# A change to a kernel

A Trainium2 kernel in raw Bass. Each change is traced through the code before it is run; then its result is given, and at the end why.

## The inputs

The reference program's inputs, by name, type and shape:

~~~text
x: float32 [32, 128, 128]
ctx_1024: float32 [32, 77, 128]
L0_attn_Wq: float32 [1024, 128]
L0_attn_Wk: float32 [1024, 128]
L0_attn_Wv: float32 [1024, 128]
L0_attn_Wg: float32 [8, 128]
L0_attn_bg: float32 [8]
L0_attn_Wdl: float32 [96, 128]
L0_attn_Lparam: float32 [8, 12]
L0_attn_Wo: float32 [128, 1024]
L0_attn_ln_g: float32 [128]
L0_attn_ln_b: float32 [128]
L0_xattn_Wq: float32 [128, 128]
L0_xattn_bq: float32 [128]
L0_xattn_Wk: float32 [128, 128]
L0_xattn_bk: float32 [128]
L0_xattn_Wv: float32 [128, 128]
L0_xattn_bv: float32 [128]
L0_xattn_Wo: float32 [128, 128]
L0_xattn_bo: float32 [128]
L0_ffn_norm_weight: float32 [128]
L0_ffn_gate_w: float32 [8, 128]
L0_ffn_w1: float32 [8, 256, 128]
L0_ffn_b1: float32 [8, 256]
L0_ffn_w2: float32 [8, 128, 256]
L0_ffn_b2: float32 [8, 128]
L1_attn_Wqkv: float32 [384, 128]
L1_attn_Wout: float32 [128, 128]
L1_attn_Wpos: float32 [16, 4]
L1_attn_coeffs: float32 [4, 101]
L1_xattn_ln_gamma: float32 [128]
L1_xattn_ln_beta: float32 [128]
L1_xattn_w_q: float32 [128, 1024]
L1_xattn_w_kv: float32 [128, 2048]
L1_xattn_w_out: float32 [1024, 128]
L1_xattn_b_out: float32 [128]
L1_xattn_gate: float32 [1]
L1_ffn_router_w: float32 [16, 128]
L1_ffn_gate_up_proj: float32 [16, 128, 256]
L1_ffn_down_proj: float32 [16, 128, 128]
L1_ffn_shared_gate_w: float32 [512, 128]
L1_ffn_shared_up_w: float32 [512, 128]
L1_ffn_shared_down_w: float32 [128, 512]
~~~

## The kernel

This version passes the check below. Parts that the changes do not touch are left out, as marked.

~~~python
from collections import namedtuple
from contextlib import ExitStack
import numpy as np
import concourse.bass as bass
from concourse import mybir
F32 = mybir.dt.float32
BF16 = mybir.dt.bfloat16
U32 = mybir.dt.uint32
I32 = mybir.dt.int32
ALU = mybir.AluOpType
ACT = mybir.ActivationFunctionType
AX = mybir.AxisListType
P = 128
BATCH = 32
T = 128
D = 128
M = 77
G = 4
GROUPS = BATCH // G
GT = G * T
GM = G * M
LN_EPS = 1e-5
RMS_EPS = 1e-6
CREDIT = 1
def at(i, per_group, k):
    if isinstance(i, int):
        return max(i * per_group + k, 0) + CREDIT
    return i * per_group + (k + CREDIT)
def turns(engine, turn):
    with engine.Fori(0, GROUPS - 1) as i:
        turn(i, True)
    turn(GROUPS - 1, False)
class Chain:
    def __init__(self, engine, semaphore, i, per_group):
        self.engine, self.semaphore, self.i, self.per_group, self.links = engine, semaphore, i, per_group, 0
    def link(self, instruction):
        self.links += 1
        instruction.then_inc(self.semaphore, 1)
        self.engine.wait_ge(self.semaphore, at(self.i, self.per_group, self.links))
# ... lines 40 to 46 stand in the diff
        self.nc, self.ctx = nc, ctx
        self.block = None
        self.credited = []
        self.taken, self.cleared, self.used = [], [], []
        self.set_back = ctx.enter_context(nc.semaphore("semaphores_set_back"))
        self.passed = ctx.enter_context(nc.semaphore("set_back_passed"))
        self.x = self.sbuf("x_all", [P, BATCH, D])
        self.ident = self.sbuf("ident", [P, P])
        self.minus_half = self.sbuf("minus_half", [P, G])
        self.eps = {LN_EPS: self.sbuf("ln_eps", [P, G]), RMS_EPS: self.sbuf("rms_eps", [P, G])}
        self.spare = self.sbuf("spare", [P, 1])
        self.bank = ctx.enter_context(nc.psum_tensor("bank", [P, 8, 512], F32))
    def sbuf(self, name, shape, dtype=F32):
        return self.ctx.enter_context(self.nc.sbuf_tensor(name, shape, dtype))
    def wait_set_back(self, engine):
        engine.wait_ge(self.set_back, 1)
        engine.sem_inc(self.passed, 1)
    def semaphore(self, name):
        s = self.ctx.enter_context(self.nc.semaphore(name))
        self.credited.append(s)
        return s
    def plain_semaphore(self, name):
        if self.cleared:
            return self.cleared.pop()
        self.taken.append(self.ctx.enter_context(self.nc.semaphore(name)))
        return self.taken[-1]
    def use_again(self):
        self.used, self.taken = self.taken, []
        self.cleared = self.used[::-1]
    def hold_vector(self):
        self.nc.vector.tensor_copy(self.spare[:, :], self.minus_half[:, 0:1])
class Moments:
    def __init__(self, core, sbuf, name, eps=LN_EPS):
        self.core, self.nc, self.eps = core, core.nc, eps
        self.stats = sbuf(name + "_stats", [P, G, 6])
        self.moments = sbuf(name + "_moments", [P, G, 2])
        self.variance = sbuf(name + "_variance", [P, G])
        self.rstd = sbuf(name + "_rstd", [P, G])
        self.moments_ready = core.semaphore(name + "_moments_ready")
        self.variance_ready = core.semaphore(name + "_variance_ready")
        self.rstd_ready = core.semaphore(name + "_rstd_ready")
    def moments_by_vector(self, chain, source):
        nc = self.nc
        for n in range(G):
            last = nc.vector.bn_stats(self.stats[:, n, :], source(n))
        chain.link(last)
        self.core.hold_vector()
        for n in range(G):
            last = nc.vector.bn_aggr(self.moments[:, n, :], self.stats[:, n, :])
        last.then_inc(self.moments_ready, 1)
    def rstd_by_gpsimd(self, pool, i):
        nc = self.nc
        pool.wait_ge(self.moments_ready, at(i, 1, 1))
        nc.gpsimd.tensor_tensor(self.variance[:, :], self.moments[:, :, 1], self.core.eps[self.eps][:, :],
                                ALU.add).then_inc(self.variance_ready, 1)
        pool.wait_ge(self.variance_ready, at(i, 1, 1))
        nc.gpsimd.tensor_tensor(self.rstd[:, :], self.variance[:, :], self.core.minus_half[:, :],
                                ALU.pow).then_inc(self.rstd_ready, 1)
    def scaled_by_vector(self, dve, i, out, source, ready):
        nc = self.nc
        dve.wait_ge(self.rstd_ready, at(i, 1, 1))
        for n in range(G):
            nc.vector.tensor_scalar(out[:, n, :], source(n), self.moments[:, n, 0:1], self.rstd[:, n:n + 1],
                                    ALU.subtract, ALU.mult).then_inc(ready, 1)
class Norm(Moments):
    def __init__(self, core, sbuf, name):
        super().__init__(core, sbuf, name)
        self.xn = sbuf(name + "_xn", [P, G, D])
        self.xnT = sbuf(name + "_xnT", [P, GT])
# ... lines 116 to 132 left out
class Weights:
    def __init__(self, core):
        self.core, self.loads, self.landed, self.count = core, [], {}, {}
    def load(self, stage, name, shape, source, dtype=F32):
        if stage not in self.landed:
            self.landed[stage] = self.core.ctx.enter_context(self.core.nc.semaphore(f"{stage}_weights_landed"))
            self.count[stage] = 0
        tile = self.core.sbuf(name, shape, dtype)
        self.loads.append((stage, tile, source))
        self.count[stage] += 16
# ... lines 143 to 203 left out
def stage1(nc, core, w, a, scratch, bias_dram, waits, following):
    with ExitStack() as local:
        def sbuf(name, shape, dtype=F32):
            return local.enter_context(nc.sbuf_tensor(name, shape, dtype))
# ... lines 208 to 276 left out
        x_ready = sem("s1_x_ready")
# ... lines 278 to 281 left out
        waits.update(x_of=lambda engine, g: engine.wait_ge(x_ready, g + 1),
                     memory=lambda engine: engine.wait_ge(out_done, BATCH),
                     score_banks=lambda pe: pe.wait_ge(aT_ready, UNITS1),
                     work_bank=lambda pe: pe.wait_ge(y_ready, BATCH))
        FIRST, LAST = -2 * G, BATCH + 3
# ... lines 287 to 302 left out
        for step in range(FIRST, LAST):
# ... lines 304 to 378 left out
        def _(pool):
# ... lines 380 to 398 left out
            def operands_of(g):
                pool.wait_ge(drained, place["sums", g] + 1)
                if g == 0:
                    pool.wait_ge(constants_landed, 64)
                    pool.wait_ge(w.landed["s1"], w.count["s1"])
# ... lines 404 to 433 left out
            def add_to_x(g):
# ... lines 435 to 442 left out
                nc.gpsimd.tensor_tensor(x, x, z[:, :, :], ALU.add).then_inc(x_ready, 1)
# ... lines 444 to 451 left out
            for step in range(FIRST, LAST):
# ... lines 453 to 467 left out
        def _(act):
# ... lines 469 to 531 left out
            for step in range(FIRST, LAST):
# ... lines 533 to 566 left out
        def _(dve):
# ... lines 568 to 592 left out
            def magnitude_of(g):
                dve.wait_ge(drained, place["small", g] + 1)
                if g == 0:
                    dve.wait_ge(w.landed["s1_first"], w.count["s1_first"])
# ... lines 597 to 658 left out
            def z_of(g):
                dve.wait_ge(rstd2_ready, g + 1)
                if g:
                    dve.wait_ge(x_ready, g)
# ... lines 663 to 666 left out
            for step in range(FIRST, LAST):
# ... lines 668 to 693 left out
        def _(pe):
# ... lines 695 to 714 left out
            def small_of(g):
                into = fill("small", g)
                if g == 0:
                    pe.wait_ge(w.landed["s1_first"], w.count["s1_first"])
# ... lines 719 to 799 left out
            def filters():
                into = fill("filtered", 0)
                pe.wait_ge(w.landed["bias"], w.count["bias"])
# ... lines 803 to 816 left out
            for step in range(FIRST, LAST):
# ... lines 818 to 839 left out
                if step == SOFT:
                    pe.wait_ge(w.landed["s1_fold"], w.count["s1_fold"])
# ... lines 842 to 863 left out
    def __init__(self, core, sbuf, name, keys, bias=None, shares=False):
        self.core, self.nc, self.keys, self.bias, self.shares = core, core.nc, keys, bias, shares
# ... lines 866 to 959 left out
def narrow_attention(nc, core, w, s, t, before, stack, ctxT_dram=None, bias=None):
# ... lines 961 to 964 left out
    def sbuf(name, shape, dtype=F32):
        return stack.enter_context(nc.sbuf_tensor(s + name, shape, dtype))
# ... lines 967 to 983 left out
    def x_at(b, count=1):
        b = (b + first * G) % BATCH
        return core.x[:, b:b + count, :]
# ... lines 987 to 991 left out
    cleared = sem(s + "_cleared")
# ... lines 993 to 1017 left out
    x_ready = sem(s + "_x_ready")
# ... lines 1019 to 1058 left out
    def by_gpsimd(pool, piece, following=None):
# ... lines 1060 to 1093 left out
        if piece == "norm":
            pool.wait_ge(w.landed[s], w.count[s])
# ... lines 1096 to 1105 left out
        before.memory(pool)
# ... lines 1107 to 1112 left out
        for b in range(BATCH):
            if b + 1 < BATCH:
                own_of(b + 1)
            if not cross:
                lower(b)
                if b == 0:
                    before.work_bank(pool)
                    clear_values()
                before.gather(pool, b)
# ... lines 1122 to 1130 left out
    def by_scalar(act, piece, following=None):
# ... lines 1132 to 1175 left out
        def keep_pT(b, part):
            if b >= 2:
                act.wait_ge(weighed, b - 1)
            elif not cross:
                before.work_bank(act)
# ... lines 1181 to 1190 left out
        if piece == "keys":
            act.wait_ge(w.landed[s], w.count[s])
# ... lines 1193 to 1203 left out
        before.memory(act)
# ... lines 1205 to 1231 left out
    def by_vector(dve, piece, following=None):
        def moments_of(g):
            before.x_of(dve, g)
# ... lines 1235 to 1284 left out
        def add_to_x(b):
# ... lines 1286 to 1289 left out
            nc.vector.tensor_tensor(x, bank[:, WORK, OUT], x, ALU.add).then_inc(x_ready, 1)
        if piece == "norm":
            moments_of(0)
            if cross:
                dve.wait_ge(w.landed[s], w.count[s])
# ... lines 1295 to 1297 left out
        if piece == "first":
            before.memory(dve)
            first_scores()
            return
        if cross:
            before.memory(dve)
# ... lines 1304 to 1326 left out
    def by_tensor(pe, piece, following=None):
# ... lines 1328 to 1358 left out
        def scores_of(b):
# ... lines 1360 to 1363 left out
            else:
                before.score_banks(pe)
# ... lines 1366 to 1380 left out
        def weigh(b):
            pe.wait_ge(drained, max(place["p", b, 3], place["v", b // G]) + 1)
            pe.wait_ge(ones_ready, 1)
            if b:
                pe.wait_ge(x_ready, b)
            else:
                before.work_bank(pe)
# ... lines 1388 to 1396 left out
        def output_of(b):
            pe.wait_ge(o_ready, b + 1)
            if b:
                pe.wait_ge(x_ready, b)
            nc.tensor.matmul(bank[:, WORK, OUT], oT[:, b % 2, :], t["o"][:, :], start=True,
                             stop=True).then_inc(out_done, 1)
        if piece == "keys":
            pe.wait_ge(w.landed[s], w.count[s])
            if cross:
                fold_bias()
            project_k(0)
            return
        if piece == "flip":
            flip_xn(0)
            return
        if piece == "opened":
            pe.wait_ge(drained, place["k", 0] + 1)
            return
        if piece == "queries":
            project_q(0)
            return
        if piece == "scores":
            scores_of(0)
            return
        for step in range(BATCH + 3):
            g = step // G + 1
            if step >= 3:
                output_of(step - 3)
            if cross and step < BATCH:
                scores_of(step)
            if cross and step % G == 3 and g < GROUPS:
                project_k(g)
            if cross and 2 <= step < BATCH + 2:
                weigh(step - 2)
            if 1 <= step <= BATCH:
                flip_p(step - 1, 0)
            if not cross and step % G == 3 and g < GROUPS:
                project_k(g)
            if not cross and 2 <= step < BATCH + 2:
                weigh(step - 2)
            if step % G == 3 and g < GROUPS:
                project_q(g)
            if step % G == 1 and step < BATCH:
                project_v(step // G)
            if 1 <= step <= BATCH:
                flip_p(step - 1, 1)
            if step % G == 2 and g < GROUPS:
                flip_xn(g)
            if not cross and step + 1 < BATCH:
                scores_of(step + 1)
            if following and step <= BATCH:
                following.by_tensor(pe, step)
            if following and step == BATCH + 1:
                pe.wait_ge(drained, len(place))
                following.by_tensor(pe, "flip")
    def main(following=None):
        nonlocal p, peak, pT, v, ones, inverse, oT
        with ExitStack() as local:
            def late(name, shape):
                return local.enter_context(nc.sbuf_tensor(s + name, shape, F32))
            pT = late("_pT", [P, 2, H, T])
            inverse = late("_inverse", [P, T])
            oT = late("_oT", [P, 2, T])
            v = late("_v", [P, G, LANES, LANES * STEP])
            ones = late("_ones", [P, LANES * STEP])
            if cross:
                p = late("_p", [P, 2, H, keys])
                peak = late("_peak", [P, 2, H])
            @core.block.sync
            def _(sp):
                if cross:
                    for g in range(1, GROUPS):
# ... lines 1469 to 1474 stand in the diff
            @core.block.scalar
            def _(act):
                by_scalar(act, "main", following)
            @core.block.vector
            def _(dve):
                by_vector(dve, "main", following)
            @core.block.tensor
            def _(pe):
                by_tensor(pe, "main", following)
    after = After(x_of=lambda engine, g: engine.wait_ge(x_ready, G * (g + 1)),
                  memory=lambda engine: engine.wait_ge(x_ready, BATCH), score_banks=None, work_bank=None,
                  gather=None, turns=Turns(place, filled, drained, flip_bank, wait_turn))
    return Opening(lambda sp: load_ctx(sp, 0), by_gpsimd, by_scalar, by_vector, by_tensor, main), after
E3, HID = 8, 256
CHUNKS = HID // P
# ... lines 1490 to 1496 stand in the diff
    w.s3_w1T = w.load("s3", "w_s3_w1T", [P, E3 * HID], a["s3_w1T"])
    w.s3_b1 = w.load("s3", "w_s3_b1", [P, E3 * CHUNKS], a["s3_b1T"])
    w.s3_w2T = w.load("s3", "w_s3_w2T", [P, E3 * CHUNKS, D], a["s3_w2T"].rearrange("(c p) d -> p c d", p=P))
    w.s3_b2 = w.load("s3", "w_s3_b2", [E3, D], a["s3_b2"])
    w.s3_count = w.load("s3", "w_s3_count", [P, E3], a["count"][0:E3].unsqueeze(0).to_broadcast([P, E3]))
DENSE = 3
SORTED = GROUPS - DENSE
TILES3 = SORTED * G * 2 + E3
# ... lines 1505 to 1510 stand in the diff
UNITS3 = DENSE * E3
AHEAD_OF_TILES = E3
RETURNED = 4
OPEN3 = {"norm": 17, "flip": 19, "keys": 20, "queries": 21, "scores": 23}
DENSE_FIRST = GROUPS - DENSE
STARTS3 = {1: 1, 2: 9}
ORDER3 = [g for g in range(DENSE, GROUPS)] + [g for g in range(DENSE)]
COUNTED, SETTLED = 1, 3
AHEAD = {G * m + 8: m for m in range(GROUPS - 2)}
SENT = range(DENSE, GROUPS)
def sent_at(phase):
    return {G * (g - DENSE) + phase: g for g in SENT}
ROUTED_AT = [[(name, sent_at(phase)[step]) for phase, name in ((16, "ahead or combine"), (12, "xnT"), (13, "logits"))
              if step in sent_at(phase)] for step in range(BATCH + 1)]
TOKENS_AT, X_AT, GAP_AT = sent_at(10) | {G * SORTED + 10: 0}, sent_at(12) | {G * SORTED + 12: 0}, sent_at(15)
CHOSEN_AT, RUNNING_AT, RANKED_AT = sent_at(14), sent_at(15), sent_at(17)
SENT_AT = {step + k: (g, (2 * k, 2 * k + 1)) for step, g in sent_at(18).items() for k in range(2) if step + k < BATCH}
def home(g):
    return (g + DENSE_FIRST) % GROUPS
def slot_of(g, phase):
    if g == 0:
        return {3: 0, 4: 0, 5: 1, 6: 1}.get(phase)
    return STARTS3[g] + phase if g in STARTS3 else None
def group_in(slot, phase):
    found = [g for g in ORDER3 if slot_of(g, phase) == slot]
    return found[0] if found else None
def stage3(nc, core, w, a, sorted_dram, done_dram, regions_cleared, before, stack):
    def sbuf(name, shape, dtype=F32):
        return stack.enter_context(nc.sbuf_tensor("s3_" + name, shape, dtype))
    stats = sbuf("stats", [P, G, 6])
    moments = sbuf("moments", [P, GROUPS, G, 2])
    variances = sbuf("variances", [P, 2, G])
    scales = sbuf("scales", [P, GROUPS, 2, G])
    minus_mean = sbuf("minus_mean", [P, G])
    shifts = sbuf("shifts", [P, GROUPS, 2, G])
    kept = sbuf("kept", [P, GROUPS, G])
    tokens = sbuf("tokens", [P, TOKENS, G, D])
    dense_xnT = sbuf("dense_xnT", [P, 2, GT])
    rowsT = sbuf("rowsT", [P, 2, GT])
    hT = sbuf("hT", [P, 2, CHUNKS, GT])
    total = sbuf("total", [P, 2, G, D])
    routed = sbuf("routed", [P, 2, G, D])
    combineT = sbuf("combineT", [E3, GT])
    zero = sbuf("zero", [P, GT])
    best = sbuf("best", [P, G, 8])
    where = sbuf("where", [P, G, 8], U32)
    logits = sbuf("logits", [P, G, E3])
    gap = sbuf("gap", [P, G])
    index = sbuf("index", [P, BATCH, 2])
    share = sbuf("share", [P, BATCH, 2])
    own = sbuf("own", [P, BATCH, 2, E3])
    shared_out = sbuf("shared_out", [P, G, 2, E3])
    combine = sbuf("combine", [P, 2, G, E3])
    chosen = sbuf("chosen", [P, SORTED * G, E3], BF16)
    sums = sbuf("sums", [P, E3])
    running = sbuf("running", [P, SORTED + 1, E3], BF16)
    earlier = sbuf("earlier", [P, P], BF16)
    ones = sbuf("ones", [P, P], BF16)
    no_rows = sbuf("no_rows", [P, E3])
    ahead = sbuf("ahead", [P, G, E3])
    passed_by = sbuf("passed_by", [P, G, 2, E3])
    rank = sbuf("rank", [P, SORTED * G, 2])
    slot = sbuf("slot", [P, G, 2])
    slot_index = sbuf("slot_index", [P, SORTED * G, 2], U32)
    done_index = sbuf("done_index", [P, SORTED * G, 2], U32)
    counts = sbuf("counts", [P, E3])
    rows = tokens[:, 0:FLIGHTS, :, :].rearrange("p f n d -> p (f n) d")
    sorted_xnT = rowsT
    b1_all = b2_all = h = padded = ends = starts = gaps = passed = skipped = owner = owners = owners_index = None
    pairs = pairs_index = place = done = None
    def sem(name):
        return core.ctx.enter_context(nc.semaphore("s3_" + name))
# ... lines 1583 to 1603 left out
    cleared = sem("cleared")
# ... lines 1605 to 1608 left out
    rows_landed = [sem(f"rows_landed{k}") for k in range(FLIGHTS)]
    routed_stored = [sem(f"routed_stored{k}") for k in range(2)]
    gathered = [sem(f"gathered{k}") for k in range(2)]
    hidden_done = sem("hidden_done")
    hT_ready = sem("hT_ready")
    expert_done = sem("expert_done")
    out_used = sem("out_used")
    x_ready = sem("x_ready")
    added = sem("added")
    bank = core.bank
    TURNS, HIDDEN, OUT = (7, 0), 2, (1, 6)
    ALL_ROWS = E6 * REGION // P
    tiles_dram = sorted_dram.rearrange("(k p) d -> k p d", p=P)
    routes, turn = {}, {}
    def take(*user):
        turn[user] = len(turn)
    def take_unit(k):
        for phase, name in ((2, "xnT"), (3, "logits"), (5, "ahead or combine")):
            if group_in(k, phase) is not None:
                take(name, group_in(k, phase))
        if k == COUNTED:
            take("counts", 0)
        if group_in(k, 6) in range(DENSE):
            take("offset", group_in(k, 6))
    take("xnT", 0)
    for k in range(AHEAD_OF_TILES):
        take_unit(k)
    take("rows", 0)
    take("rows", 1)
    for q in range(QUADS3):
        if q + 2 < QUADS3:
            take("rows", q + 2)
        for c in range(CHUNKS):
            take("hidden", q, c)
    for k in range(AHEAD_OF_TILES, UNITS3):
        take_unit(k)
    def at(k):
        return k if k < AHEAD_OF_TILES else k + QUADS3
    def hidden_ahead(k):
        return k * CHUNKS + (0 if k < AHEAD_OF_TILES else QUADS3)
    FIRST = AHEAD_OF_TILES
    def in_front(name, g):
        return g in SENT and name in ("xnT", "logits", "ahead or combine")
    def filled_of(name, g):
        return before.turns.filled if in_front(name, g) else filled
    def drained_of(name, g):
        return before.turns.drained if in_front(name, g) else drained
    def place_of(name, g):
        return before.turns.place[name, g] if in_front(name, g) else turn[name, g]
    def turn_bank(*user):
        return before.turns.bank(*user) if in_front(*user[:2]) else TURNS[turn[user] % 2]
    def nth(g):
        return ORDER3.index(g)
    def xnT_of(g):
        return dense_xnT[:, g % 2, :] if g < DENSE else sorted_xnT[:, g % 2, :]
    def tokens_of(g):
        return tokens[:, SORTED if g < DENSE else g - DENSE, :, :]
    ROUTED = 8
    RANKED = 4
    def routed_links(g):
        return ROUTED * nth(g)
    def ranked_links(g):
        return RANKED * (g - DENSE)
    def hidden_at(q, n):
        return bank[:, HIDDEN + 2 * (q % 2) + n // 2, n % 2 * HID:(n % 2 + 1) * HID]
    def clear_regions(sp, g):
        sp.wait_ge(zero_ready, 1)
        for k in CLEARINGS_AT[g]:
            if k < CLEARINGS3:
                clear_rows(sp, LOWER, k, cleared)
# ... lines 1679 to 1686 stand in the diff
    def by_sync(sp):
        sp.wait_ge(gap_ready, SORTED + 1)
        for tile, source in ((b1_all, a["s3_b1"]), (b2_all, a["s3_b2"].rearrange("e d -> (e d)"))):
            sp.dma_start(tile[:, :], source.unsqueeze(0).to_broadcast(tile.shape)).then_inc(biases_landed, 16)
        def load(q):
            for n in range(q * G, (q + 1) * G, 2):
                pair = nc.sync.value_load(pairs_index[0:1, n // 2:n // 2 + 1], min_val=0, max_val=ALL_ROWS ** 2 - 1)
                for k, tile in enumerate((pair & (ALL_ROWS - 1), pair >> ALL_ROWS.bit_length() - 1)):
                    sp.dma_start(rows[:, (n + k) % (FLIGHTS * G), :],
                                 tiles_dram[bass.ds(tile & (ALL_ROWS - 1), 1), :, :].rearrange("k p d -> p (k d)")
                                 ).then_inc(rows_landed[q % FLIGHTS], 16)
        sp.wait_ge(pairs_ready, 1)
        sp.wait_ge(dispatched, SORTED * G * 2 * 16)
        for q in range(FLIGHTS):
            load(q)
        for q in range(QUADS3):
            if q + FLIGHTS < QUADS3:
                sp.wait_ge(filled, turn["rows", q] + 1)
                load(q + FLIGHTS)
# ... lines 1706 to 1713 stand in the diff
            if g:
                pool.wait_ge(shifts_ready, g)
            var = moments[:, g, :, 1]
            nc.gpsimd.tensor_scalar(minus_mean[:, :], moments[:, g, :, 0], -1.0, 0.0, ALU.mult, ALU.add)
            nc.gpsimd.tensor_scalar(variances[:, 0, :], var, 1.0, LN_EPS, ALU.mult, ALU.add)
            nc.gpsimd.tensor_scalar(variances[:, 1, :], var, 1.0 + RMS_EPS, LN_EPS * RMS_EPS, ALU.mult,
                                    ALU.add).then_inc(variances_ready, 1)
            pool.wait_ge(variances_ready, g + 1)
            nc.gpsimd.tensor_tensor(scales[:, g, :, :], variances[:, :, :],
                                    core.minus_half[:, :].unsqueeze(1).to_broadcast([P, 2, G]),
                                    ALU.pow).then_inc(scales_ready, 1)
            pool.wait_ge(scales_ready, g + 1)
            nc.gpsimd.tensor_tensor(shifts[:, g, :, :], scales[:, g, :, :],
                                    minus_mean[:, :].unsqueeze(1).to_broadcast([P, 2, G]), ALU.mult)
            nc.gpsimd.tensor_scalar(kept[:, g, :], scales[:, g, 0, :], 1.0, 1.0, ALU.mult,
                                    ALU.add).then_inc(shifts_ready, 1)
        def dispatch(g, n):
            b = (g - DENSE) * G + n
            if n == 0:
                if g == DENSE:
                    pool.wait_ge(cleared, CLEARINGS3 * 16)
                pool.wait_ge(ranking_v, ranked_links(g) + RANKED)
                pool.wait_ge(tokens_ready, G * (nth(g) + 1))
            for k in range(2):
                nc.gpsimd.indirect_dma_start(
                    out=sorted_dram[:, :], out_offset=bass.IndirectOffsetOnAxis(ap=slot_index[:, b, k:k + 1], axis=0),
                    in_=tokens_of(g)[:, n, :], in_offset=None).then_inc(dispatched, 16)
        def add_total(g):
            pool.wait_ge(out_used, at(E3 * (g + 1) - 1) + 1)
            pool.wait_ge(x_normed, nth(g) + 1)
            x = core.x[:, home(g) * G:(home(g) + 1) * G, :]
            nc.gpsimd.tensor_tensor(x, x, total[:, g % 2, :, :], ALU.add).then_inc(x_ready, 1)
        if piece == 0:
            nc.gpsimd.memset(zero[:, :], 0.0).then_inc(zero_ready, 1)
            pool.wait_ge(w.landed["s6"], w.count["s6"])
            nc.gpsimd.memset(ones[:, :], 1.0)
            nc.gpsimd.memset(no_rows[:, :], 0.0)
            nc.gpsimd.memset(running[:, 0, :], 0.0)
            nc.gpsimd.tensor_copy(earlier[:, :], w.earlier[:, :]).then_inc(constants_ready, 1)
        if piece in AHEAD:
            scales_of(AHEAD[piece])
        if piece in SENT_AT:
            g, batches = SENT_AT[piece]
            for n in batches:
                dispatch(g, n)
        if piece == "norm":
            scales_of(GROUPS - 2)
            return
        if piece != "main":
            return
        before.memory(pool)
        scales_of(GROUPS - 1)
        for step, g in sent_at(18).items():
            for n in range(G):
                if step + n // 2 >= BATCH:
                    dispatch(g, n)
        pool.wait_ge(gap_ready, SORTED + 1)
        for used in core.used:
            pool.sem_clear(used)
        pool.sem_inc(core.set_back, 1)
        add_total(0)
        for k in range(FIRST, UNITS3):
            if k == E3 * 2 + 1:
                add_total(1)
            bring_back(pool, DENSE + (k - FIRST) // G, (k - FIRST) % G)
            if k == OPEN3["norm"]:
                following.by_gpsimd(pool, "norm")
            if k == OPEN3["keys"]:
                following.by_gpsimd(pool, "keys")
        add_total(DENSE - 1)
    def gather(pool, step):
# ... lines 1785 to 1813 left out
    def by_scalar(act, piece, following=None):
# ... lines 1815 to 1857 left out
        def keep_offset(g):
            act.wait_ge(filled, turn["offset", g] + 1)
            if g >= 2:
                act.wait_ge(x_ready, g - 1)
# ... lines 1862 to 1892 left out
        if piece in range(BATCH + 1):
# ... lines 1894 to 1902 left out
            if piece in TOKENS_AT:
                act.wait_ge(w.landed["s3"], w.count["s3"])
# ... lines 1905 to 1952 left out
    def by_vector(dve, piece, following=None):
        def moments_of(g):
            before.x_of(dve, g)
# ... lines 1956 to 1965 left out
        def route(g):
# ... lines 1967 to 2000 left out
            if g < DENSE:
                link(nc.vector.tensor_tensor(shared_out[:, :, :, :], own[:, batches, :, :],
                                             share[:, batches, :].unsqueeze(3).to_broadcast([P, G, 2, E3]), ALU.mult))
                if g >= 2:
                    dve.wait_ge(out_used, at(E3 * (g - 1) - 1) + 1)
# ... lines 2006 to 2027 left out
        def settle():
# ... lines 2029 to 2062 left out
            link(nc.vector.tensor_reduce(done[:, :], place[:, :, :], AX.X, ALU.add))
            link(nc.vector.tensor_tensor(done[:, :], done[:, :], rank[:, :, :].rearrange("p n k -> p (n k)"), ALU.add))
            nc.vector.tensor_copy(done_index[:, :, :].rearrange("p n k -> p (n k)"), done[:, :]).then_inc(done_ready, 1)
        def add_expert(k):
# ... lines 2067 to 2070 left out
            else:
                dve.wait_ge(out_used, u)
# ... lines 2073 to 2076 left out
            last.then_inc(out_used, 1)
# ... lines 2078 to 2088 left out
        def keep_routed(q, owned):
# ... lines 2090 to 2096 left out
            last.then_inc(out_used, 1)
        if piece in range(BATCH + 3):
            if piece % G == 3 and piece > G:
                moments_of(piece // G - 1)
            if piece in CHOSEN_AT:
                g = CHOSEN_AT[piece]
                if g == DENSE:
                    dve.wait_ge(w.landed["s3"], w.count["s3"])
                    dve.wait_ge(w.landed["s6"], w.count["s6"])
# ... lines 2106 to 2112 left out
        dve.wait_ge(w.landed["s3"], w.count["s3"])
        dve.wait_ge(w.landed["s6"], w.count["s6"])
        before.memory(dve)
# ... lines 2116 to 2147 left out
    def by_tensor(pe, piece, following=None):
        def fill(*user):
            if in_front(*user[:2]):
                return before.turns.wait(pe, *user)
# ... lines 2152 to 2212 left out
        def output_of(k):
            u = at(k)
            pe.wait_ge(hT_ready, CHUNKS * (k + 1))
            if u >= 2:
                pe.wait_ge(out_used, u - 1)
# ... lines 2218 to 2250 left out
        def output_of_tiles(q, owned):
            u = FIRST + q
            pe.wait_ge(drained, turn["hidden", q, CHUNKS - 1] + 1)
            pe.wait_ge(out_used, u - 1)
# ... lines 2255 to 2260 left out
        if piece in range(BATCH + 1):
            for name, g in ROUTED_AT[piece]:
                pe.wait_ge(w.landed["s3"], w.count["s3"])
# ... lines 2264 to 2273 left out
        pe.wait_ge(w.landed["s3"], w.count["s3"])
        before.memory(pe)
# ... lines 2276 to 2300 left out
                later = owners_of(q + 1)
                hidden_of_tiles(q + 1, later)
            else:
                hidden_of(FIRST)
            if q + 2 < QUADS3:
                flip_rows(q + 2)
            if q:
                output_of_tiles(q - 1, past)
            flip_hidden(q)
            past, now = now, later
        output_of_tiles(QUADS3 - 1, past)
        for k in range(FIRST, UNITS3):
            if k == OPEN3["flip"]:
                core.wait_set_back(pe)
                pe.wait_ge(drained, len(turn))
                following.by_tensor(pe, "flip")
            if k == OPEN3["keys"]:
                following.by_tensor(pe, "keys")
            if k == OPEN3["queries"]:
                pe.wait_ge(out_used, at(k - 1) + 1)
                following.by_tensor(pe, "queries")
            if k == OPEN3["scores"]:
                following.by_tensor(pe, "scores")
            unit(k)
        pe.wait_ge(out_used, at(UNITS3 - 2) + 1)
    def main(following):
        nonlocal b1_all, b2_all, h, padded, ends, starts, gaps, passed, skipped, owner, owners, owners_index, pairs, pairs_index
        nonlocal place, done
        with ExitStack() as local:
            def late(name, shape, dtype=F32):
                return local.enter_context(nc.sbuf_tensor("s3_" + name, shape, dtype))
            b1_all = late("b1_all", [P, E3 * HID])
            b2_all = late("b2_all", [P, E3 * D])
            h = late("h", [P, 2, G, HID])
            padded = late("padded", [P, 2, E3], I32)
            ends = late("ends", [P, E3])
            starts = late("starts", [P, E3])
            gaps = late("gaps", [1, E3])
            passed = late("passed", [1, TILES3, E3 - 1])
            skipped = late("skipped", [1, TILES3, E3 - 1])
            owner = late("owner", [1, 2, TILES3])
            owners = late("owners", [1, 2, QUADS3, G])
            owners_index = late("owners_index", [1, QUADS3], I32)
            pairs = late("pairs", [1, 2, TILES3 // 2, 2])
            pairs_index = late("pairs_index", [1, TILES3 // 2], I32)
            place = late("place", [P, SORTED * G * 2, E3])
            done = late("done", [P, SORTED * G * 2])
            @core.block.sync
            def _(sp):
                by_sync(sp)
            @core.block.gpsimd
            def _(pool):
                by_gpsimd(pool, "main", following)
            @core.block.scalar
            def _(act):
                by_scalar(act, "main", following)
            @core.block.vector
            def _(dve):
                by_vector(dve, "main", following)
            @core.block.tensor
            def _(pe):
                by_tensor(pe, "main", following)
    def x_of(engine, g):
        if g < DENSE:
            engine.wait_ge(x_ready, g + 1)
        elif g < DENSE + RETURNED:
            engine.wait_ge(added, 2 * (g - DENSE + 1))
        else:
            add_results(engine, g)
# ... lines 2370 to 2376 stand in the diff
def ramp_constants():
    signal = np.linspace(0.0, 1.0, RES).astype(np.float32)
    distance = np.abs(np.arange(SPAN) - (T - 1)).astype(np.float32) / np.float32(T - 1)
    row = np.clip(np.round(distance * (RES - 1)).astype(np.int64), 0, RES - 1)
    before = row[None, :] - np.arange(TAPS)[:, None]
    return np.where(before >= 0, signal[np.maximum(before, 0)], 0.0).astype(np.float32)
def bias_weights(w, a):
    w.ramp = w.load("bias", "w_ramp", [TAPS, SPAN], a["ramp"])
    w.coeffsT = w.load("bias", "w_coeffsT", [TAPS, FILTERS], a["s4_coeffsT"])
    w.wposT = w.load("bias", "w_wposT", [FILTERS, H], a["s4_wposT"])
    w.flip = w.load("bias", "w_flip", [P, P], a["flip"])
    w.bias = w.core.sbuf("pos_bias", [P, H, T])
DH5 = 64
PAIRS = H * DH5 // P
MP = 80
QUAD = 4
TILES5 = H * MP // P
LEFT = 16
WIDE = LEFT + 3 * LANE
BANKS5 = [range(k, min(k + QUAD, TILES5)) for k in range(0, TILES5, QUAD)]
LAST5 = len(BANKS5) - 1
BEFORE = 3
SCORE5, RING, RINGS, OUT = 0, 4, 3, 7
class Ring:
    def __init__(self, core):
        self.filled = core.plain_semaphore("ring_filled")
        self.drained = core.plain_semaphore("ring_drained")
        self.place = {}
    def take(self, *user):
        self.place[user] = len(self.place)
    def bank(self, *user):
        return RING + self.place[user] % RINGS
    def fill(self, pe, *user):
        if self.place[user] >= RINGS:
            pe.wait_ge(self.drained, self.place[user] - RINGS + 1)
        return self.bank(*user)
def stage5_weights(w, a):
    w.s5_gamma = w.load("s5", "w_s5_gamma", [P, 1], a["s5_gamma"].unsqueeze(1))
    w.s5_beta = w.load("s5", "w_s5_beta", [P, 1], a["s5_beta"].unsqueeze(1))
    pairs = "(c p) d -> p c d"
    w.s5_wqT = w.load("s5", "w_s5_qT", [P, PAIRS, D], a["s5_wqT"].rearrange(pairs, p=P))
    w.s5_wkT = w.load("s5", "w_s5_kT", [P, PAIRS, D], a["s5_wkT"].rearrange(pairs, p=P))
    w.s5_wvT = w.load("s5", "w_s5_vT", [P, PAIRS, D], a["s5_wvT"].rearrange(pairs, p=P))
    w.s5_wo = w.load("s5", "w_s5_o", [P, PAIRS, D], a["s5_wo"].rearrange(pairs, p=P))
    w.s5_bo = w.load("s5", "w_s5_bo", [P, D], a["s5_bo"].unsqueeze(0).to_broadcast([P, D]))
    w.s5_gate = w.load("s5", "w_s5_gate", [P, 1], a["s5_gate"].unsqueeze(0).to_broadcast([P, 1]))
def lane_pieces():
    lanes = [[] for _ in range(LANES)]
    for k in range(TILES5 * LANES):
        head, row = divmod(LANE * k, MP)
        if row + LANE <= MP:
            lanes[k % LANES].append((k // LANES, head, LEFT + row, True, True))
        else:
            lanes[k % LANES].append((k // LANES, head, LEFT + row, True, False))
            lanes[k % LANES].append((k // LANES, head + 1, LEFT + row - MP, False, True))
    return [(LANE * lane, *piece) for turn in zip(*lanes, strict=True) for lane, piece in enumerate(turn)]
def stage5(nc, core, w, ctxT_dram, route, x_from):
    with ExitStack() as local:
        def sbuf(name, shape, dtype=F32):
            return local.enter_context(nc.sbuf_tensor(name, shape, dtype))
        stats = sbuf("s5_stats", [P, G, 6])
        moments = sbuf("s5_moments", [P, 2, G, 2])
        variance = sbuf("s5_variance", [P, G])
        rstd = sbuf("s5_rstd", [P, 2, G])
        xn = sbuf("s5_xn", [P, G, D])
        xn2 = sbuf("s5_xn2", [P, G, D])
        xnT = sbuf("s5_xnT", [P, GT])
        kq = sbuf("s5_kq", [P, H, D])
        vo = w.bias
# ... lines 2446 to 2464 left out
        cleared = sem("s5_cleared")
# ... lines 2466 to 2481 left out
        x_ready = sem("s5_x_ready")
# ... lines 2483 to 2523 left out
        def _(pool):
            x_from(pool)
            pool.wait_ge(w.landed["s5"], w.count["s5"])
            pool.wait_ge(w.landed["s6"], w.count["s6"])
# ... lines 2528 to 2568 left out
        def _(act):
            x_from(act)
            act.wait_ge(w.landed["s5"], w.count["s5"])
            act.wait_ge(w.landed["s6"], w.count["s6"])
# ... lines 2573 to 2628 left out
        def _(dve):
            x_from(dve)
            dve.wait_ge(w.landed["s5"], w.count["s5"])
            dve.wait_ge(w.landed["s6"], w.count["s6"])
# ... lines 2633 to 2678 left out
            def add_to_x(b):
# ... lines 2680 to 2682 left out
                nc.vector.tensor_tensor(x, bank[:, OUT, 0:D], x, ALU.add).then_inc(x_ready, 1)
                if b % G == G - 1:
                    dve.wait_ge(x_ready, b + 1)
# ... lines 2686 to 2718 left out
        def _(pe):
            x_from(pe)
            pe.wait_ge(w.landed["s5"], w.count["s5"])
            pe.wait_ge(w.landed["s6"], w.count["s6"])
# ... lines 2723 to 2744 left out
            pieces = lane_pieces()
            ends = [max(k for k, piece in enumerate(pieces) if piece[1] in tiles) for tiles in BANKS5]
            def values_of(b):
                g, into = b // G, {}
                for k, (lane, tile, head, column, start, stop) in enumerate(pieces):
# ... lines 2750 to 2779 left out
            def weigh(b):
                pe.wait_ge(drained, max(place["p", b, LAST5], place["v", b, LAST5]) + 1)
                if b:
                    pe.wait_ge(x_ready, b)
# ... lines 2784 to 2815 left out
        def x_to(engine):
            engine.wait_ge(x_ready, BATCH)
# ... lines 2818 to 2822 left out
PHASES = 11
LAG = G + 2
def stage6_weights(w, a):
    w.s6_routerT = w.load("s6", "w_s6_routerT", [P, E6], a["s6_routerT"])
    w.s6_count = w.load("s6", "w_s6_count", [P, E6], a["count"].unsqueeze(0).to_broadcast([P, E6]))
# ... lines 2828 to 2836 left out
class Routing:
    def __init__(self, core, w, stack, sorted_dram, regions_cleared):
        self.core, self.nc, self.w, self.sorted_dram = core, core.nc, w, sorted_dram
        self.regions_cleared = regions_cleared
        def sbuf(name, shape, dtype=F32):
            return stack.enter_context(core.nc.sbuf_tensor("s6_" + name, shape, dtype))
# ... lines 2843 to 2860 left out
        self.before = sbuf("before", [P, BATCH, E6])
# ... lines 2862 to 2896 left out
    def take_turns(self, step):
        for g, k in self.phases(step):
# ... lines 2899 to 2902 left out
            if k == 5:
                self.ring.take("before", g)
# ... lines 2905 to 2909 left out
    def by_vector(self, dve, step):
        nc, w = self.nc, self.w
        for g, k in self.phases(step):
# ... lines 2913 to 2959 left out
            if k == 6:
                dve.wait_ge(self.ring.drained, self.ring.place["before", g] + 1)
                nc.vector.tensor_tensor(self.own[:, :, :], self.before[:, batches, :], self.chosen[:, batches, :],
# ... lines 2963 to 2971 left out
    def by_gpsimd(self, pool, step):
        nc = self.nc
        for g, k in self.phases(step):
# ... lines 2975 to 2993 left out
            if k == 7:
                if g == 0:
                    pool.wait_ge(self.regions_cleared, CLEARINGS * 16)
# ... lines 2997 to 3004 left out
    def by_scalar(self, act, step):
        nc, bank, ring = self.nc, self.core.bank, self.ring
        for g, k in self.phases(step):
# ... lines 3008 to 3022 left out
            if k == 5:
                act.wait_ge(ring.filled, ring.place["before", g] + 1)
                nc.scalar.copy(self.before[:, g * G:(g + 1) * G, :].rearrange("p n e -> p (n e)"),
                               bank[:, ring.bank("before", g), 0:G * E6]).then_inc(ring.drained, 1)
    def by_tensor(self, pe, step):
        nc, bank, ring = self.nc, self.core.bank, self.ring
        for g, k in self.phases(step):
# ... lines 3030 to 3043 left out
            if k == 5:
                into = ring.fill(pe, "before", g)
# ... lines 3046 to 3058 left out
def stage6(nc, core, w, route, out, sorted_dram, done_dram, x_from):
    with ExitStack() as local:
        def sbuf(name, shape, dtype=F32):
            return local.enter_context(nc.sbuf_tensor(name, shape, dtype))
# ... lines 3063 to 3074 left out
        done = sbuf("s6_done", [P, BATCH])
# ... lines 3076 to 3088 left out
        x_ready = sem("s6_x_ready")
# ... lines 3090 to 3103 left out
        LAST = (GROUPS - 1) * G + LAG + PHASES
# ... lines 3105 to 3113 left out
        for step in range(BATCH + 2, LAST):
# ... lines 3115 to 3155 left out
        def _(pool):
            x_from(pool)
            for step in range(BATCH + 2, LAST):
# ... lines 3159 to 3170 left out
        def _(act):
# ... lines 3172 to 3202 left out
            for step in range(BATCH + 2, LAST):
# ... lines 3204 to 3221 left out
        def _(dve):
# ... lines 3223 to 3229 left out
            def add_shared(i):
                dve.wait_ge(down_done, i + 1)
                x = core.x[:, i * G:(i + 1) * G, :]
                nc.vector.tensor_tensor(x, bank[:, SUM, :].rearrange("p (n d) -> p n d", d=D), x,
                                        ALU.add).then_inc(x_ready, 1)
# ... lines 3235 to 3283 left out
            def done_places():
# ... lines 3285 to 3290 left out
                nc.vector.tensor_reduce(done[:, :], place[:, :, :], AX.X, ALU.add).then_inc(settled, 1)
                dve.wait_ge(settled, 15)
                nc.vector.tensor_tensor(done[:, :], done[:, :], route.rank[:, :], ALU.add).then_inc(settled, 1)
                dve.wait_ge(settled, 16)
                nc.vector.tensor_copy(done_index[:, :], done[:, :]).then_inc(done_ready, 1)
# ... lines 3296 to 3303 left out
            def add_routed(i):
                dve.wait_ge(gathered, (i + 1) * G * 16)
                dve.wait_ge(x_ready, i + 1)
                x = core.x[:, i * G:(i + 1) * G, :]
                nc.vector.tensor_tensor(x, x, rows[:, i * G:(i + 1) * G, :], ALU.add).then_inc(summed, 1)
            for step in range(BATCH + 2, LAST):
# ... lines 3310 to 3326 left out
        def _(pe):
# ... lines 3328 to 3342 left out
            def shared_down(i):
                pe.wait_ge(hidden_ready, unit(SHARED * i + SHARED - 1) + 1)
                if i:
                    pe.wait_ge(x_ready, i)
# ... lines 3347 to 3389 left out
            for step in range(BATCH + 2, LAST):
# ... lines 3391 to 3400 left out
            for q in range(QUADS6):
# ... lines 3402 to 3406 left out
                if q:
                    expert_down(q - 1, before)
                expert_flip(q)
                before, now = now, later
            expert_down(QUADS6 - 1, before)
# ... lines 3412 to 3414 left out
def laid_out(inputs):
# ... lines 3416 to 3436 left out
    out["count"] = np.arange(16, dtype=np.float32)
# ... lines 3438 to 3453 left out
def program(nc, a, out):
# ... lines 3455 to 3458 left out
    with ExitStack() as ctx:
        core = Core(nc, ctx)
# ... lines 3461 to 3468 left out
        regions_cleared = ctx.enter_context(nc.semaphore("regions_cleared"))
        with nc.Block() as block:
            core.block = block
            waits = {}
            after1 = After(**{name: lambda *q, name=name: waits[name](*q) for name in After._fields[:4]},
                       gather=None)
# ... lines 3475 to 3477 left out
            with ExitStack() as middle:
                third, after3 = stage3(nc, core, w, a, sorted_dram, done_dram, regions_cleared, after2, middle)
# ... lines 3480 to 3483 left out
            def fourth_done(engine):
                after4.memory(engine)
                engine.wait_ge(regions_cleared, CLEARINGS * 16)
            with ExitStack() as routing:
                route = Routing(core, w, routing, sorted_dram, regions_cleared)
# ... lines 3489 to 3491 left out
            def _(sp):
                for stage in w.landed:
                    sp.wait_ge(w.landed[stage], w.count[stage])
# ... lines 3495 to 3504 left out
~~~

## The check

Each version is built for the chip and then run in the instruction-level simulator with its race detector on. The run must end, and the outputs must be finite and agree with the reference within bounds. A version can fail by a data race, a semaphore race, a deadlock, NaN or inf, wrong values, a read of memory that it has not written, or a refusal by the build. The simulator fills memory that was never written with NaN and refuses most reads of bytes that still belong to an earlier tile. The race detector takes semaphore waits and drains, with what follows from them, as order. Queue order serves between TensorE's matmuls and transposes, except in the row-tile case below; on another engine it does not order a compute instruction's write after an earlier compute instruction's read, whatever the distance. It also counts as data races, when nothing orders them, two engines on one PSUM bank and 32-partition quadrant, reads included; two matmuls from different row tiles of one tiling mode into one bank and quadrant; and two Pool instructions in which different Q7 cores both read or both write the same 16 partitions, the cores being counted from each operand's start partition. A wait on an engine's compute instruction covers its earlier compute instructions. Most reads of SBUF or PSUM bytes last written under another tensor's name are refused, padding included.

## Change 1, to the kernel above

~~~diff
--- before.py
+++ after.py
@@ -40,7 +40,7 @@
     def end(self):
         assert self.links == self.per_group, (self.links, self.per_group)
 Opening = namedtuple("Opening", "by_sync by_gpsimd by_scalar by_vector by_tensor main")
-After = namedtuple("After", "x_of memory score_banks work_bank gather turns", defaults=(None,))
+After = namedtuple("After", "x_of memory score_banks work_bank gather turns clear", defaults=(None, None))
 Turns = namedtuple("Turns", "place filled drained bank wait")
 class Core:
     def __init__(self, nc, ctx):
@@ -1469,6 +1469,11 @@
                         load_ctx(sp, g)
                         if following and g >= 2:
                             following.by_sync(sp, g)
+                else:
+                    core.wait_set_back(sp)
+                    for k in range(LATE3):
+                        sp.wait_ge(x_ready, 3 * k + 1)
+                        before.clear(sp, k)
             @core.block.gpsimd
             def _(pool):
                 by_gpsimd(pool, "main", following)
@@ -1490,7 +1495,7 @@
 E6 = 16
 TILES6 = BATCH + E6
 REGION = BATCH * T
-CLEARINGS = 8
+CLEARINGS = 12
 def stage3_weights(w, a):
     w.s3_norm = w.load("s3", "w_s3_norm", [P, 1], a["s3_norm"].unsqueeze(1))
     w.s3_gateT = w.load("s3", "w_s3_gateT", [P, E3], a["s3_gateT"])
@@ -1505,6 +1510,7 @@
 QUADS3 = TILES3 // G
 REGION3 = SORTED * GT
 CLEARINGS3 = 4
+LATE3 = 8
 CLEARINGS_AT = {2: (0, 1), 3: (2, 3), 4: (4,), 5: (5,), 6: (6,), 7: (7,)}
 FLIGHTS = 4
 TOKENS = SORTED + 1
@@ -1679,8 +1685,8 @@
             else:
                 clear_rows(sp, slice(E3 * REGION3, E6 * REGION), k - CLEARINGS3, regions_cleared)
     LOWER = slice(0, E3 * REGION3)
-    def clear_rows(sp, region, k, done):
-        count = (region.stop - region.start) // CLEARINGS3
+    def clear_rows(sp, region, k, done, pieces=CLEARINGS3):
+        count = (region.stop - region.start) // pieces
         piece = sorted_dram[region.start + k * count:region.start + (k + 1) * count, :]
         sp.dma_start(piece.rearrange("(p j) d -> p (j d)", p=P).rearrange("p (r c) -> p r c", c=GT),
                      zero[:, :].unsqueeze(1).to_broadcast([P, count * D // P // GT, GT])).then_inc(done, 16)
@@ -1706,8 +1712,8 @@
             sp.wait_ge(out_used, FIRST + q + 1)
             sp.dma_start(done_dram[q * GT:(q + 1) * GT, :].rearrange("(n p) d -> p n d", p=P),
                          routed[:, q % 2, :, :]).then_inc(routed_stored[q % 2], 16)
-        for k in range(CLEARINGS3):
-            clear_rows(sp, LOWER, k, regions_cleared)
+    def clear_late(sp, k):
+        clear_rows(sp, LOWER, k, regions_cleared, LATE3)
     def by_gpsimd(pool, piece, following=None):
         def scales_of(g):
             pool.wait_ge(moments_ready, g + 1)
@@ -2370,7 +2376,7 @@
     LAST = UNITS3 + QUADS3
     after = After(x_of=x_of, memory=lambda engine: engine.wait_ge(core.set_back, 1),
                   score_banks=lambda pe: pe.wait_ge(hT_ready, CHUNKS * UNITS3),
-                  work_bank=lambda pe: pe.wait_ge(out_used, LAST), gather=gather)
+                  work_bank=lambda pe: pe.wait_ge(out_used, LAST), gather=gather, clear=clear_late)
     return Opening(clear_regions, by_gpsimd, by_scalar, by_vector, by_tensor, main), after
 FILTERS, TAPS, RES = 4, 101, 64
 SPAN = 2 * T - 1
~~~

### Trace

1. The diff, in order.
- `After` gains a last field `clear`, and `defaults` grows to two.
- The non-cross `main` gets a sync body: `core.wait_set_back(sp)`, eight waits on `x_ready`, eight calls `before.clear(sp, k)`.
- `CLEARINGS` goes from 8 to 12.
- `LATE3 = 8` is new.
- `clear_rows` takes `pieces`, default `CLEARINGS3`.
- The loop of four lower clears leaves the end of `by_sync`. `clear_late` stands in its place.
- Stage 3's `after` carries `clear=clear_late`.

2. The namedtuple. The fields are x_of, memory, score_banks, work_bank, gather, turns, clear. Two defaults cover turns and clear. `after1` fills `_fields[:4]` plus `gather=None`, which is complete. The attention's own `after` passes gather and turns by name, and clear becomes None. Is `before.clear` ever None where it is called? The call is under `else` of `if cross`, and the same non-cross path calls `before.gather(pool, b)`. Only stage 3's `after` has a real gather, so `before` is that tuple and `clear` is `clear_late`.

3. Shapes. SORTED = 8 - 3 = 5, REGION3 = 5 * 512 = 2560, and LOWER is rows 0 to 20480. With pieces = 8, count = 2560. Piece 0 is rows 0:2560, piece 3 is 7680:10240, and piece 7 is 17920:20480, the exact end. Per piece j = 2560/128 = 20, so each partition row has 20 * 128 = 2560 elements, and splitting by c = 512 gives r = 5. The source broadcast has count * D // P // GT = 2560 * 128 // 128 // 512 = 5. Both sides are [128, 5, 512]. The calls without `pieces` still divide by 4: 5120 rows (r = 10) in the lower region and 11264 rows (r = 22) in the upper. No partition step appears in a later dimension on the SBUF side, and a source may repeat, as the Trainium skill's DMA page allows.

4. Semaphore totals. `CLEARINGS_AT` lists k = 0 to 7. k = 0..3 increment `cleared`, in total 64, which matches `CLEARINGS3 * 16`. k = 4..7 increment `regions_cleared` by 64. The late ones add 8 * 16 = 128, in total 192 = 12 * 16. The two printed waits, in `fourth_done` and in `Routing.by_gpsimd` at k == 7, both ask for `CLEARINGS * 16` = 192. Can a different set of increments reach 192? No, 192 is the full total, so all twelve transfers must have landed, which is what the skill's DMA page requires of a shared count.

5. The sync waits. Threshold 3 * k + 1 runs 1, 4, 7, ..., 22. `add_to_x(b)` increments `x_ready` once per b, up to 32. One engine, VectorE, makes these increments, and every threshold is below 32. Does VectorE or anything in stage 4 wait for the late clears? `regions_cleared` is waited for in `fourth_done` and in the routing, whose object is made after stage 4. Hence no cycle shows: sync advances with stage 4, and the consumers come later.

6. The reused semaphore. Stage 4's `x_ready` may be one of the cleared semaphores, which could still hold an old count of stages 1 or 2. Does sync read such a count? GpSimd runs `pool.sem_clear(used)` for all of them and then `pool.sem_inc(core.set_back, 1)`. Sync runs `engine.wait_ge(self.set_back, 1)` first. The wait on `x_ready` is therefore after the clear. TensorE uses the same call before its flip.

7. The side effect: `engine.sem_inc(self.passed, 1)` now happens once more. Would a printed wait on `passed` see a changed count? None is printed; a consumer in a left-out line cannot be judged. Nothing shown relies on an exact number.

8. DRAM order against stage 3. The removed loop stood after the loop over q, whose last lines include `sp.wait_ge(out_used, FIRST + q + 1)`. For q = QUADS3 - 1 that wait covers consumption of the last tile, so the row loads have landed. Earlier sync waits for `dispatched` at SORTED * G * 2 * 16, so the scatters have landed too. The first pieces' clears to the same rows were covered by `cleared` at 64 before the first scatter. The waits on `dispatched` and `out_used` stay in `by_sync`, and sync issues stage 4's body later in its own stream, so the clears remain behind them. Only the clears moved, and no wait went with the removed loop.

9. DRAM order against stage 6. The routing's scatter into `sorted_dram` has 192 in front of it at g == 0. The late pieces are disjoint from one another and from the upper pieces. Stage 4's gather uses the `routed` results; its lines are left out, but stage 3 stores those in `done_dram`, and the late clears touch only `sorted_dram`.

10. The source tile. `zero` is written by the memset in piece 0, and sync waited for `zero_ready` in `clear_regions`. Is it still allocated while stage 4 runs? It comes from `stack`, here `middle`, the same stack as the tables that `gather` needs during stage 4's main. It therefore outlives that main, unlike the `late` tiles of stage 3, which may be reused at once. No printed write touches it afterwards.

11. Release of `zero`. After `middle` closes, routing and stage 5 tiles can take its bytes while the last clear, issued at `x_ready` = 22, still reads. Stage 5's GpSimd, ScalarE, VectorE and TensorE all begin with `x_from`. If that is `fourth_done`, as its name and place suggest, each waits for 192 and the reads are over. Stage 5's sync body is left out; any load there must already wait for stage 4 memory, and the only such hook passed in is `x_from`.

12. Names. `LOWER` is bound in stage 3 before any call, and `LATE3` is a module constant. Sync has no other printed work in stage 4 that these waits could delay.

13. Weighing. No fault follows from the printed lines. The riskiest new access is the late read of `zero` together with the write of `sorted_dram` during stage 4. It is closed by `engine.wait_ge(regions_cleared, CLEARINGS * 16)` at 192, and on the near side by the retained `out_used` waits. What remains open is an unseen consumer of `passed` and the unseen stage 5 sync body. The forecast is that the version passes.

Verdict before the run: it passes the check (chance of passing: 84 in 100).

### Result

The version passed the check.

## Why change 1 passed

A near version failed with a semaphore race:

~~~text
SemaphoreRace: SP (I-13027) waits for semaphore $138 s2_x_ready >= 1 but is not ordered after Pool (I-9013) (cleared it to 0), which can make it false again: on hardware the wait may pass before that, after it, or never.
~~~

From that version to this one:

~~~diff
--- before.py
+++ after.py
@@ -1471,4 +1471,5 @@
                             following.by_sync(sp, g)
                 else:
+                    core.wait_set_back(sp)
                     for k in range(LATE3):
                         sp.wait_ge(x_ready, 3 * k + 1)
~~~

The riskiest place is the new wait `sp.wait_ge(x_ready, 3 * k + 1)`. The near version's message names that semaphore `s2_x_ready`. `plain_semaphore` hands back semaphores from `self.cleared`, so this attention counts on one that stage 2 already used. In stage 3's main, Pool runs `pool.sem_clear(used)` over all of them and then `pool.sem_inc(core.set_back, 1)`.

The near version differs only by lacking `core.wait_set_back(sp)`. Sync's first wait, `>= 1` at k = 0, was then unordered with Pool's clear to 0. Stage 2's old count could satisfy it, and the clear could make it false again, as the message says. Sync's `out_used` waits in `by_sync` do not follow from that clear. In the passing version `engine.wait_ge(self.set_back, 1)` puts the clear first. The deciding rule comes from the message: a wait for the new counts of a cleared and reused semaphore must be ordered after the clear, which can otherwise make it false again.

The other risk is the later scatter into `sorted_dram`. Four upper and eight lower clears give 12 * 16 = 192, exactly `CLEARINGS * 16`, so that wait needs every transfer. Earlier use of the lower rows is behind sync's retained waits on `dispatched` and `out_used`. Only the simulator run is shown; a chip run is not run.

The trace in hindsight. Step 6 decided it: it followed the reused semaphore from `pool.sem_clear(used)` through `set_back` to sync's first wait. The near message confirms its "may be" and names stage 2's semaphore. The recount agrees: late pieces of 2560 rows with r = 5, thresholds 1 to 22, total 192.

Step 13 ranked the read of `zero` and the write of `sorted_dram` as riskiest; the near run puts the sharper risk in step 6. Step 7 left open a consumer of `passed`, and step 11 guessed that `x_from` is `fourth_done` and left stage 5's sync body open. Steps 9 and 10 also lean on unprinted lines, for the gather and for the life of `middle`. The pass settles these doubts for the simulator.

To carry over. When an engine gains a wait on a semaphore taken from a reused set, check that this engine is first ordered after the clear, and that a moved batch of counted transfers still sums to the exact total its consumers await.
